# A change to a kernel

A Trainium2 kernel in Tile for eight cores. Each change is traced through the code before it is run; then its result is given, and at the end why.

## The inputs

From the reference program:

~~~python
kernel_name = 'mk_recurrent_d1_jaxref_r8_89405d'
_drawn_inputs = setup_float32
def setup_float32(seed: int=0):
    np.random.seed(seed)
    _w = jnp.asarray
    def _L0_attn_setup():
        import jax, jax.numpy as jnp
        import numpy as np
        D = 128
        H = 16
        DH = D // H
        key = jax.random.key(0)
        ks = jax.random.split(key, 7)
        s = 0.02
        return {'z': jax.random.normal(ks[0], (8, 128, D), dtype=jnp.float32), 'ln_w': jnp.ones((D,), dtype=jnp.float32), 'ln_b': jnp.zeros((D,), dtype=jnp.float32), 'W_qkv': jax.random.normal(ks[1], (D, 3 * D), dtype=jnp.float32) * s, 'b_qkv': jnp.zeros((3 * D,), dtype=jnp.float32), 'W_proj': jax.random.normal(ks[2], (D, D), dtype=jnp.float32) * s, 'b_proj': jnp.zeros((D,), dtype=jnp.float32)}
    _L0_attn_in = _L0_attn_setup()
    def _L0_ffn_setup():
        import jax, jax.numpy as jnp
        import numpy as np
        from jax import lax
        D = 128
        H = 512
        E = 8
        TOPK = 2
        key = jax.random.key(0)
        ks = jax.random.split(key, 7)
        s = 0.02
        return {'x': jax.random.normal(ks[0], (2, 256, D), dtype=jnp.float32), 'W1': jax.random.normal(ks[1], (E, D, H), dtype=jnp.float32) * s, 'b1': jnp.zeros((E, H), dtype=jnp.float32), 'W2': jax.random.normal(ks[2], (E, H, D), dtype=jnp.float32) * s, 'b2': jnp.zeros((E, D), dtype=jnp.float32), 'Wr': jax.random.normal(ks[3], (D, E), dtype=jnp.float32) * s, 'br': jnp.zeros((E,), dtype=jnp.float32)}
    _L0_ffn_in = _L0_ffn_setup()
    _d = {'L0_attn_z': _L0_attn_in['z'], 'L0_attn_ln_w': _L0_attn_in['ln_w'], 'L0_attn_ln_b': _L0_attn_in['ln_b'], 'L0_attn_W_qkv': _L0_attn_in['W_qkv'], 'L0_attn_b_qkv': _L0_attn_in['b_qkv'], 'L0_attn_W_proj': _L0_attn_in['W_proj'], 'L0_attn_b_proj': _L0_attn_in['b_proj'], 'L0_ffn_W1': _L0_ffn_in['W1'], 'L0_ffn_b1': _L0_ffn_in['b1'], 'L0_ffn_W2': _L0_ffn_in['W2'], 'L0_ffn_b2': _L0_ffn_in['b2'], 'L0_ffn_Wr': _L0_ffn_in['Wr'], 'L0_ffn_br': _L0_ffn_in['br']}
    _x0 = _d['L0_attn_z']
    _d['L0_attn_z'] = jax.random.normal(jax.random.fold_in(jax.random.key(0), 1), (4, 1024, 128), dtype=_x0.dtype)
    del _x0
    return _d
def setup_float32(seed=0):
    import zlib
    import numpy as np
    out = dict(_drawn_inputs(seed))
    spreads = {'L0_attn_ln_w': (1.0, 0.6),
     'L0_attn_ln_b': (0.0, 0.8),
     'L0_attn_b_qkv': (0.0, 0.8),
     'L0_attn_b_proj': (0.0, 0.8),
     'L0_ffn_b1': (0.0, 0.8),
     'L0_ffn_b2': (0.0, 0.1),
     'L0_ffn_br': (0.0, 0.1)}
    factors = {'L0_attn_W_qkv': 8.0, 'L0_attn_W_proj': 8.0, 'L0_ffn_W1': 2.961, 'L0_ffn_W2': 2.671}
    for name, (base, spread) in spreads.items():
        noise = np.random.default_rng([zlib.crc32(name.encode()), seed]).standard_normal(out[name].shape)
        drawn = base * np.exp(spread * noise) if base else spread * noise
        out[name] = jnp.asarray(drawn.astype(out[name].dtype))
    for name, factor in factors.items():
        out[name] = (out[name] * factor).astype(out[name].dtype)
    return out
def setup_inputs():
    return {k: jnp.asarray(v).astype(jnp.bfloat16) for k, v in setup_float32(0).items()}
~~~

## The kernel

This version passes the check below. Parts that the changes do not touch are left out, as marked.

~~~python
import math
from contextlib import ExitStack
import concourse.bass as bass
import concourse.tile as tile
from concourse import mybir
from concourse.libnrt import (
    PhysicalAddress,
    get_dma_mask_from_physical,
    logical_to_physical_core_id,
)
FP32 = mybir.dt.float32
BF16 = mybir.dt.bfloat16
I32 = mybir.dt.int32
I16 = mybir.dt.int16
# ... lines 15 to 17 left out
P = 128
D = 128
H = 16
DH = 8
E = 8
HID = 512
EPS = 1e-5
LOG2E = 1.4426950408889634
QSCALE = 128.0 * LOG2E / math.sqrt(DH)
EXP_SCALE = math.log(2.0) / 128.0
EXP_STEPS = (0, 43, 85)
EXP_W = (331 / 1024, 259.5 / 1024, 206 / 1024)
# ... lines 30 to 35 stand in the diff
    nc = tc.nc
    out = outs[0]
    z = ins["L0_attn_z"]
    ET = mybir.EngineType
    pid = nc.sync.partition_id()
    half = nc.sync.snap(pid % 2)
    off_own = half * 512
    off_oth = 512 - half * 512
    ctx = ExitStack()
    order_ctx = ExitStack()
# ... lines 46 to 56 stand in the diff
    w1last = const.tile([P, E, HID], BF16, name="w1last")
    w1 = const.tile([P, E, HID], BF16, name="w1")
    w2 = const.tile([P, E, 4, D], BF16, name="w2")
    wqkv = const.tile([P, 3 * D], BF16, name="wqkv")
    wp = const.tile([P, D], BF16, name="wp")
    wr = const.tile([P, E], BF16, name="wr")
    b2 = const.tile([E, D], BF16, name="b2")
# ... lines 64 to 66 left out
    bqk = const.tile([1, 2 * D], BF16, name="bqk")
    bpb = const.tile([P, D], BF16, name="bpb")
    brb = const.tile([P, E], BF16, name="brb")
    W1 = ins["L0_ffn_W1"]
    W2 = ins["L0_ffn_W2"]
    row = lambda ap: ap.rearrange("(o c) -> o c", o=1)
    col = lambda ap: ap.rearrange("(p o) -> p o", o=1)
    nc.sync.dma_start(out=xall[:, 0:4, :], in_=z[0, bass.ds(off_own, 512), :].rearrange("(p n) d -> p n d", n=4))
    nc.sync.dma_start(out=xall[:, 4:8, :], in_=z[0, bass.ds(off_oth, 512), :].rearrange("(p n) d -> p n d", n=4))
    def load_w1(eng, e0, e1):
        eng.dma_start(out=w1raw[:, e0:e1, :], in_=W1[e0:e1].rearrange("e d h -> d e h"))
        eng.dma_start(out=w1last[0:127, e0:e1, :],
                      in_=W1[e0:e1, 127, :].rearrange("(o e) h -> o e h", o=1).broadcast_to([127, e1 - e0, HID]))
    def load_w2(eng, e0, e1):
        eng.dma_start(out=w2[:, e0:e1], in_=W2[e0:e1].rearrange("e (p c) d -> p e c d", c=4))
    nc.scalar.preload_act_table(ACT.Sqrt)
    nc.scalar.dma_start(out=wr[:], in_=ins["L0_ffn_Wr"][:, :])
    nc.scalar.dma_start(out=brb[:], in_=row(ins["L0_ffn_br"]).broadcast_to([P, E]))
    nc.scalar.dma_start(out=lnw[:], in_=col(ins["L0_attn_ln_w"]))
    nc.scalar.dma_start(out=lnb[:], in_=col(ins["L0_attn_ln_b"]))
    nc.scalar.dma_start(out=bqk[:], in_=row(ins["L0_attn_b_qkv"][0:2 * D]))
    load_w1(nc.sync, 0, 2)
    nc.sync.dma_start(out=w1[127:128], in_=ins["L0_ffn_b1"].rearrange("(o e) h -> o e h", o=1))
    nc.sync.dma_start(out=wqkv[:], in_=ins["L0_attn_W_qkv"][:, :])
    load_w1(nc.sync, 2, 4)
    nc.sync.dma_start(out=b2[:], in_=ins["L0_ffn_b2"][:, :])
# ... lines 93 to 96 left out
    nc.sync.dma_start(out=wp[:], in_=ins["L0_attn_W_proj"][:, :])
    nc.sync.dma_start(out=bv[:], in_=col(ins["L0_attn_b_qkv"][2 * D:3 * D]))
    nc.sync.dma_start(out=bpb[:], in_=row(ins["L0_attn_b_proj"]).broadcast_to([P, D]))
    def zeros(shape, name, eng=None):
        n = math.prod(shape[1:])
        t = const.tile([shape[0], n // 2], FP32, name=name)
        (eng or nc.gpsimd).memset(t[:], 0.0)
        return t[:].bitcast(BF16)
    warm = const.tile([P, 512], BF16, name="warm")
    nc.vector.memset(warm[:], 0.0)
    vaugs = [nc_v.rearrange("p (c h r) -> p c h r", c=8, h=H)
             for nc_v in [zeros([P, 8 * H * 32], "vaug0", nc.vector)]]
    ident = zeros([P, P], "ident")
    nc.gpsimd.affine_select(out=ident, in_=ident, compare_op=ALU.not_equal, fill=1.0,
                            base=0, pattern=[[-1, P]], channel_multiplier=1)
# ... lines 112 to 115 left out
    wqp = zeros([P, 256], "wqp").rearrange("p (t b r) -> p t b r", t=2, b=8)
    wkp = zeros([P, 256], "wkp").rearrange("p (t b r) -> p t b r", t=2, b=8)
# ... lines 118 to 120 left out
    one = const.tile([1, 1], BF16, name="one")
# ... lines 122 to 124 left out
    sel = zeros([P, P], "sel")
    blk = const.tile([P, 8], FP32, name="blk")
    nc.vector.tensor_reduce(out=blk[:], in_=ident.rearrange("p (b r) -> p b r", b=8), axis=AX.X, op=ALU.add)
    nc.vector.tensor_scalar(out=sel.rearrange("p (b r) -> p b r", b=8)[:, :, 8], in0=blk[:], scalar1=-0.5, scalar2=None,
                            op0=ALU.mult)
    qmask = const.tile([P, 4], FP32, name="qmask")
    nc.vector.tensor_add(qmask[:], blk[:, 0:4], blk[:, 4:8])
    sel18 = const.tile([P, 2, 9], BF16, name="sel18")
    idq = ident.rearrange("p (jj ci r) -> p jj ci r", jj=2, ci=2)
    nc.gpsimd.tensor_add(sel18[:], idq[:, :, 0, 0:9], idq[:, :, 1, 0:9])
    vaug = vaugs[0]
    for i in range(len(EXP_W)):
        vaugs.append(const.tile([P, 8, H, 9], BF16, name=f"vaug{i + 1}"))
    nc.gpsimd.memset(vaug[:, :, :, 8:9], 1.0)
    zp = const.tile([P, 8, D], BF16, name="zp")
    xnT = const.tile([P, 512], BF16, name="xnT")
    xT = const.tile([P, 512], BF16, name="xT")
    znT = const.tile([P, 1024], BF16, name="znT")
    lnw32 = const.tile([P, 2], FP32, name="lnw32")
    rst = const.tile([P, 2, 8], FP32, name="rst")
    mv = const.tile([P, 8, 2], FP32, name="mv")
    vv = const.tile([P, 2, 8], FP32, name="vv")
    mean = mv[:, :, 0]
    bn = const.tile([P, 8, 6], FP32, name="bn")
    sq = const.tile([P, 2, 4], FP32, name="sq")
    def stats(n0, n1):
        for n in range(n0, n1):
            nc.vector.bn_stats(out=bn[:, n, :], in_=xall[:, n, :])
    def aggr(n0, n1):
        for n in range(n0, n1):
            nc.vector.bn_aggr(out=mv[:, n, :], in_=bn[:, n, :])
        nc.vector.tensor_scalar(out=vv[:, 0, n0:n1], in0=mv[:, n0:n1, 1], scalar1=EPS, scalar2=None, op0=ALU.add)
        nc.vector.tensor_scalar(out=vv[:, 1, n0:n1], in0=mv[:, n0:n1, 1], scalar1=1.0 + EPS, scalar2=EPS * EPS,
                                op0=ALU.mult, op1=ALU.add)
    def w1_less_last(eng, e0, e1):
        eng.tensor_sub(w1[0:127, e0:e1, :], w1raw[0:127, e0:e1, :], w1last[0:127, e0:e1, :])
    def apply(n):
        nc.vector.tensor_scalar(out=zp[:, n, :], in0=xall[:, n, :], scalar1=mv[:, n, 0:1],
                                scalar2=rst[:, 1, n:n + 1], op0=ALU.subtract, op1=ALU.mult)
    def transpose4(src, n0):
        tp = psA.tile([P, 512], BF16, name="tp", tag="av")
        for n in range(4):
# ... lines 167 to 173 stand in the diff
    tpx = transpose4(xall, 0)
    warm_up(8)
    stats(0, 4)
    aggr(0, 4)
    nc.scalar.activation(sq[:], vv[:, :, 0:4], ACT.Sqrt)
    nc.scalar.preload_act_table(ACT.Gelu)
    stats(4, 6)
    nc.vector.reciprocal(rst[:, :, 0:4], sq[:])
    for n in range(4):
        nc.vector.tensor_scalar(
            out=xn[:, n, 0:127], in0=xall[:, n, 0:127], scalar1=mv[:, n, 0:1],
            scalar2=rst[:, 0, n:n + 1], op0=ALU.subtract, op1=ALU.mult)
    tp = psA.tile([P, 512], BF16, name="tp", tag="av")
    for n in range(4):
        nc.tensor.transpose(tp[:, n * P:(n + 1) * P], xn[:, n, :], ident)
    bcol = const.tile([P, 4], FP32, name="bcol")
# ... lines 190 to 194 left out
    yacc = const.tile([P, 4, D], FP32, name="yacc")
    qp = const.tile([P, 2, 4, 512], BF16, name="qp")
    kp = const.tile([P, 2, 1024], BF16, name="kp")
    w1v = w1[:].rearrange("p e (h c) -> p e c h", c=4)
    def zn_half(hf):
        tp = transpose4(zp, hf * 4)
        nc.vector.tensor_scalar(out=znT[:, hf * 512:(hf + 1) * 512], in0=tp[:], scalar1=lnw32[:, 0:1],
                                scalar2=lnw32[:, 1:2], op0=ALU.mult, op1=ALU.add)
    def router():
        nc.vector.tensor_copy(swr[:], rps[:, 4, :])
        yield
        per_tok = lambda ap: ap.broadcast_to([P, 4, E])
        per_exp = lambda t: t[:].rearrange("p (o e) -> p o e", o=1).broadcast_to([P, 4, E])
        nc.vector.tensor_mul(lg[:], per_exp(swr), per_tok(mv[:, 0:4, 0:1]))
# ... lines 209 to 211 left out
        nc.vector.tensor_mul(lg[:], lg[:], per_tok(rst[:, 0, 0:4].rearrange("p (n o) -> p n o", o=1)))
# ... lines 213 to 215 left out
        top8 = work.tile([P, 4, 8], FP32, name="top8", tag="top8")
        for n in range(4):
            nc.vector.max(out=top8[:, n, :], in_=lg[:, n, :])
        msk = work.tile([P, 4, E], FP32, name="msk", tag="msk")
        ex = work.tile([P, 4, E], FP32, name="ex", tag="ex")
        yield
        nc.vector.tensor_sub(ex[:], lg[:], top8[:, :, 0:1].broadcast_to([P, 4, E]))
        nc.vector.tensor_tensor(out=msk[:], in0=lg[:], in1=top8[:, :, 1:2].broadcast_to([P, 4, E]), op=ALU.is_ge)
        th = work.tile([P, 4, E], FP32, name="th", tag="th")
# ... lines 225 to 243 left out
    def b2_term():
        nc.vector.tensor_copy(wtb[:], wts[:])
        tp2 = psA.tile([E, 512], BF16, name="tp2", tag="av")
# ... lines 247 to 249 left out
        yps = psA.tile([P, 4, D], FP32, name="yps", tag="av")
        for n in range(4):
            nc.tensor.matmul(yps[:, n, :], lhsT=wT[:, n * P:(n + 1) * P], rhs=b2[:], start=(n == 0), stop=True,
                             skip_group_check=True)
        yw = ywp.tile([P, 4, D], FP32, name="yw", tag="yw")
        nc.vector.tensor_copy(yw[:], yps[:])
        nc.gpsimd.tensor_add(yacc[:], yacc[:], yw[:])
    def qk_bias():
        bcol_ps = psA.tile([P, 4], FP32, name="bcol_ps", tag="av")
        for i, (bp_) in enumerate((bqp, bkp)):
# ... lines 260 to 262 left out
        nc.vector.tensor_copy(bcol[:], bcol_ps[:])
    class Gelu:
        def __init__(self, e, cp, hts):
            self.e, self.cp, self.hts = e, cp, hts
            self.lag = 1
        def fill(self):
            self.ps = psS.tile([P, 1024], FP32, name="hp", tag="S")
            for ci in range(2):
                c = self.cp * 2 + ci
                sl = self.ps[:, ci * 512:(ci + 1) * 512]
                nc.tensor.matmul(sl, lhsT=w1v[:, self.e, c, :], rhs=xnT[:], start=True, stop=True)
        def act(self):
            ht = htp.tile([P, 1024], BF16, name="ht", tag="ht")
            nc.scalar.activation(ht[:], self.ps[:], ACT.Gelu)
            self.hts[self.cp] = ht
        def use(self):
            if self.cp == 0:
                return
            e, hts = self.e, self.hts
            yps = psA.tile([P, 4, D], FP32, name="yps", tag="av")
            for n in range(4):
                for c in range(4):
                    nc.tensor.matmul(yps[:, n, :],
                                     lhsT=hts[c // 2][:, (c % 2) * 512 + n * P:(c % 2) * 512 + (n + 1) * P],
                                     rhs=w2[:, e, c, :], start=(n == 0 and c == 0), stop=(c == 3),
                                     skip_group_check=True)
            yw = ywp.tile([P, 4, D], FP32, name="yw", tag="yw") if e else yacc
            nc.vector.tensor_mul(yw[:], yps[:], wts[:, :, e:e + 1].broadcast_to([P, 4, D]))
            if e:
# ... lines 292 to 386 stand in the diff
            start = key not in att.av
            if start:
                att.av[key] = psA.tile([P, 2, 256], FP32, name="av", tag="av")
                att.left[key] = 8
            av = att.av[key]
            for t, (v, p) in enumerate(self.terms):
                for jj in range(2):
                    h = self.t * 8 + jj * 4 + self.i
                    for ci in range(2):
                        r = 32 * (jj * 2 + ci)
# ... lines 397 to 414 stand in the diff
                    for hp in range(2):
                        nc.tensor.matmul(self.ps[:, n, head(g, hp):head(g, hp) + 5:4, :],
                                         lhsT=self.att.ot[:, g, hp, n * P:(n + 1) * P],
                                         rhs=sel18[:].rearrange("p h r -> p (h r)"), start=not self.started, stop=True,
                                         skip_group_check=True)
                        self.started = True
        def fill(self):
            self.alloc()
            self.sums(range(4))
        def act(self):
            rd = self.att.rden
            n0 = self.qb * 2
            nc.vector.reciprocal(rd[:, n0:n0 + 2, :], self.ps[:, :, :, 8])
            self.on = work.tile([P, 2, D], BF16, name="on", tag="on")
            for n in range(2):
                nc.vector.tensor_tensor(out=self.on[:, n].rearrange("p (h r) -> p h r", h=H), in0=self.ps[:, n, :, 0:8],
                                        in1=rd[:, n0 + n].rearrange("p (h o) -> p h o", o=1).broadcast_to([P, H, 8]),
                                        op=ALU.mult)
        def use(self):
            pass
        def turn(self):
            self.tp = psA.tile([P, 256], BF16, name="tp", tag="av")
# ... lines 437 to 446 stand in the diff
                                 stop=True, skip_group_check=True)
        def combine(self):
            tmp = work.tile([P, 2, D], FP32, name="tmp", tag="tmp")
# ... lines 450 to 485 stand in the diff
    nm = const.tile([P, 4], FP32, name="nm")
    mine = const.tile([P, 4, D], BF16, name="mine")
    def make_crow():
# ... lines 489 to 505 stand in the diff
    att = Att(qp, rden)
    gelus = [Gelu(e, cp, hts) for e, hts in enumerate([{} for _ in range(E)]) for cp in range(2)]
    def setup():
        nc.gpsimd.tensor_copy(wqp[:, :, :, 0:8], wqkv[:, 0:128].rearrange("p (t b r) -> p t b r", t=2, b=8))
        nc.gpsimd.tensor_copy(wkp[:, :, :, 0:8], wqkv[:, 128:256].rearrange("p (t b r) -> p t b r", t=2, b=8))
        nc.gpsimd.tensor_copy(bqp[:, :, :, 0:8], bqk[:, 0:128].rearrange("p (t b r) -> p t b r", t=2, b=8))
# ... lines 512 to 514 left out
    nc.scalar.copy(xT[:], tpx[:])
    rps = psA.tile([P, 5, E], FP32, name="rps", tag="av")
# ... lines 517 to 521 left out
    after = nc.vector.tensor_copy(xnT[:], tp[:])
    aggr(4, 8)
    w1_less_last(nc.vector, 1, 2)
    pow_ = nc.gpsimd.tensor_tensor(out=rst[:, 1, 4:8], in0=vv[:, 1, 4:8], in1=mhalf[:], op=ALU.pow)
    setup()
    fill_ins = [lambda: w1_less_last(nc.vector, 2, 3)]
    fill_ins += [lambda n=n: apply(n) for n in range(4)]
    fill_ins += [lambda: nc.vector.tensor_copy(lnw32[:, 0:1], lnw[:]), lambda: nc.vector.tensor_copy(lnw32[:, 1:2], lnb[:])]
    fill_ins += [lambda n=n: apply(n) for n in range(4, 7)]
    fill_ins += [lambda: zn_half(0), lambda: apply(7), qk_bias, lambda: w1_less_last(nc.vector, 3, 4), lambda: zn_half(1)]
# ... lines 532 to 538 stand in the diff
            fill_ins.pop(0)()
# ... lines 540 to 565 stand in the diff
    nc.vector.tensor_scalar(out=ok[:], in0=rsmall, scalar1=1.0 / DEN_HI, scalar2=None, op0=ALU.is_ge)
    nc.vector.scalar_tensor_tensor(out=ok[:], in0=rsmall, scalar=1.0 / DEN_LO, in1=ok[:], op0=ALU.is_le, op1=ALU.mult)
    nc.vector.tensor_reduce(out=nbadp[:], in_=ok[:], axis=AX.X, op=ALU.min)
    badb = const.tile([P, 1], BF16, name="badb")
    nc.vector.tensor_scalar(out=badb[:], in0=nbadp[:], scalar1=-1.0, scalar2=1.0, op0=ALU.mult, op1=ALU.add)
    bps = psS.tile([1, 1], FP32, name="bps", tag="S")
    nc.tensor.matmul(bps[:], lhsT=badb[:], rhs=onesb[:, 0:1], start=True, stop=True)
    s1.combine()
    badi = const.tile([1, 1], I32, name="badi")
    nc.vector.tensor_copy(badi[:], bps[:])
    nbad = nc.values_load(badi[:], engines=[ET.PE, ET.Activation, ET.DVE], min_val=0, max_val=P)
    with tc.If(nbad != 0):
        smax = const.tile([P, 4, 2, P], BF16, name="smax")
        qm = const.tile([P, 2, 4, 512], BF16, name="qm")
        rden2 = const.tile([P, 4, H], FP32, name="rden2")
        noshift = const.tile([P, 1], FP32, name="noshift")
        nc.vector.memset(smax[:], 0.0)
        shr = psA.tile([P, 1], FP32, name="shr", tag="av")
        nc.tensor.matmul(shr[:], lhsT=sel, rhs=onesb[:, 0:1], start=True, stop=True)
        nc.vector.tensor_scalar(out=noshift[:], in0=shr[:], scalar1=0.0, scalar2=None, op0=ALU.is_equal)
        nc.vector.tensor_scalar(out=qm[:].rearrange("p t i c -> p (t i c)"), in0=qp[:].rearrange("p t i c -> p (t i c)"),
                                scalar1=noshift[:, 0:1], scalar2=None, op0=ALU.mult)
        for n in range(4):
            for t in range(2):
                for b in range(8):
                    r = b // 4 * 64
                    sp = psS.tile([P, 1024], FP32, name="sp", tag="S")
                    for i in range(2):
                        nc.tensor.matmul(sp[:, i * 512:(i + 1) * 512], lhsT=qm[r:r + 64, t, b % 4, n * P:(n + 1) * P],
                                         rhs=kp[r:r + 64, t, i * 512:(i + 1) * 512], start=True, stop=True)
                    mx = work.tile([P, 1], FP32, name="mx", tag="mx")
                    nc.vector.tensor_reduce(out=mx[:], in_=sp[:], axis=AX.X, op=ALU.max)
                    nc.vector.tensor_scalar(out=smax[:, n, t, 16 * b + 8:16 * b + 9], in0=mx[:], scalar1=-1.0,
                                            scalar2=None, op0=ALU.mult)
        for t in range(2):
            tp = psA.tile([P, 512], BF16, name="tp", tag="av")
            for n in range(4):
                nc.tensor.transpose(tp[:, n * P:(n + 1) * P], smax[:, n, t, :], ident)
            for i in range(4):
                nc.vector.scalar_tensor_tensor(out=qm[:, t, i, :], in0=tp[:], scalar=qmask[:, i:i + 1], in1=qm[:, t, i, :],
# ... lines 606 to 617 stand in the diff
        for arm in tc.SwitchCoreId([ET.Pool], n=256):
            r = arm.logical % 8
            phys = logical_to_physical_core_id(arm.logical - r, arm.node_id_4, trn_type="TRN2")
            pa = PhysicalAddress.from_phys(phys)
            if r == 0:
# ... lines 623 to 639 left out
    ctx.close()
~~~

## The check

Each version is built for the chip and then run in the instruction-level simulator with its race detector on. The run must end, and the outputs must be finite and agree with the reference within bounds. A version can fail by a data race, a semaphore race, a deadlock, NaN or inf, wrong values, a read of memory that it has not written, or a refusal by the build. The simulator fills memory that was never written with NaN and refuses most reads of bytes that still belong to an earlier tile. Tile gives a tile its slot at its first write; tiles of one tag take their slots in the order in which the code first writes them, while other ready work may be reordered; a deadlock over slots is found when the kernel is built.

## Change 1, to the kernel above

~~~diff
--- before.py
+++ after.py
@@ -30,6 +30,170 @@
 EXP_BIAS = 127 * 128
 DEN_LO = 1e-30
 DEN_HI = 1e33
+def plan(prm, pool_from=10.0, njobs=64):
+    ACT, DVH, FILL, HALF, USE, SW = 0.904, 0.6, 0.262, 0.131, 0.131, 0.109
+    NE = njobs // 8
+    t = {"pe": 0.0, "act": 0.0, "dve": 0.0, "pool": pool_from}
+    ev = []
+    afree, dfree = [0.0, 0.0], [0.0, 0.0]
+    nxt = 0
+    dj, dh = None, 0
+    ready, use_cnt, used, seen = [], 0, {}, set()
+    alloc, avfree, ot, extra = [], {}, {}, {}
+    dq = []
+    mode = "f"
+    summed = summed2 = False
+    def on(e, start, dur, what):
+        s = max(t[e], start)
+        t[e] = s + dur
+        ev.append((s, len(ev), e, what))
+        return s + dur
+    def flush(limit):
+        while dq:
+            dq.sort(key=lambda x: x[0])
+            if max(t["dve"], dq[0][0]) >= limit:
+                break
+            r, d, w, after = dq.pop(0)
+            after(on("dve", r, d, w))
+    def av_ok(g):
+        if g in alloc:
+            return True
+        if alloc and alloc[-1] != g - 1:
+            return False
+        return len(alloc) < 2 or avfree.get(alloc[-2], 1e9) <= now
+    while use_cnt < njobs:
+        now = t["pe"]
+        flush(now)
+        ready.sort(key=lambda r: r[2])
+        cand = [r for r in ready if r[0] <= now and av_ok(r[2] // 8)
+                and (r[1] == 0 or (r[2] // 8, r[2] % 2) in used)]
+        fills = []
+        ia = min(range(2), key=lambda i: afree[i])
+        idv = min(range(2), key=lambda i: dfree[i])
+        if dj is not None:
+            if dfree[idv] <= now:
+                fills.append((t["dve"], "d"))
+        elif nxt < njobs - prm["tail"] and dfree[idv] <= now:
+            k = nxt
+            dveload = t["dve"] + sum(x[1] for x in dq)
+            if (k // 8, k % 2) in seen and dveload - now < prm["dslack"]:
+                fills.append((t["dve"] + 0.0, "d"))
+        if nxt < njobs and afree[ia] <= now:
+            fills.append((t["act"] - prm["abias"], "a"))
+        if not summed and all(ot.get(g, 1e9) <= now for g in range(4)) and dfree[idv] <= now and dj is None:
+            fills.append((now + 0.3, "s"))
+        fills.sort()
+        urgent = fills and fills[0][0] - now < prm["urg"]
+        do = None
+        if mode == "u":
+            do = "use" if cand and not urgent else ("fill" if fills else ("use" if cand else None))
+        else:
+            if fills:
+                do = "fill"
+            elif cand:
+                nf = min([x for x in afree + dfree if x > now] or [1e9])
+                if len(cand) >= prm["batch"] or nf - now > prm["wait"]:
+                    do = "use"
+        if do is None:
+            if not summed2 and nxt == njobs and dj is None and ot.get(NE - 2, 1e9) <= now:
+                do = "sum2"
+            elif extra.get("turn", 1e9) <= now:
+                do = "turn"
+            elif extra.get("proj", 1e9) <= now:
+                do = "proj"
+        if do == "fill":
+            kind = fills[0][1]
+            sw = SW if mode == "u" else 0
+            mode = "f"
+            if kind == "a":
+                k = nxt
+                nxt += 1
+                seen.add((k // 8, k % 2))
+                e = on("pe", now, FILL + sw, ("fill", k, ia))
+                a = on("act", e + 0.2, ACT, ("act", k))
+                afree[ia] = a + 0.1
+                ready.append([a + 0.1, 0, k, 1])
+            elif kind == "d":
+                if dj is None:
+                    dj, dh = nxt, 0
+                    nxt += 1
+                e = on("pe", now, HALF + sw, ("half", dj, dh, idv))
+                flush(max(t["dve"], e + 0.2))
+                d = on("dve", e + 0.2, DVH, ("dve", dj, dh))
+                dfree[idv] = d + 0.1
+                dh += 1
+                if dh == 2:
+                    k = dj
+                    dj = None
+                    done = []
+                    cell = {"n": 0, "t": 0}
+                    def fin(x, k=k, cell=cell):
+                        cell["n"] += 1
+                        cell["t"] = max(cell["t"], x)
+                        if cell["n"] == 2:
+                            ready.append([cell["t"] + 0.1, 1, k, 3])
+                    for i in (2, 1):
+                        p = max(t["pool"], d + 0.155) + 1.003
+                        if p - d < prm["plim"] and (i == 2 or prm["both"]):
+                            fin(on("pool", d + 0.155, 1.003, ("copy", k, i)))
+                        else:
+                            dq.append((d, 0.335, ("copy", k, i), fin))
+            else:
+                e = on("pe", now, 0.8 + sw, ("sum", idv))
+                summed = True
+                def after(x, idv=idv):
+                    dfree[idv] = x + 0.1
+                    extra["turn"] = x + 0.1
+                dfree[idv] = 1e9
+                dq.append((e + 0.2, 0.67, ("sumact",), after))
+        elif do == "use":
+            r = cand[0]
+            ready.remove(r)
+            k, g = r[2], r[2] // 8
+            if g not in alloc:
+                alloc.append(g)
+            sw = SW if mode != "u" else 0
+            mode = "u"
+            e = on("pe", now, USE * r[3] + sw, ("use", k))
+            used[(g, k % 2)] = 1
+            used[g] = used.get(g, 0) + 1
+            use_cnt += 1
+            if used[g] == 8 and g != NE - 1:
+                def after(x, g=g):
+                    avfree[g] = x + 0.1
+                    ot[g] = x + 0.1
+                dq.append((e + 0.2, 0.6, ("av", g), after))
+        elif do == "sum2":
+            summed2 = True
+            mode = "f"
+            on("pe", now, 0.6, ("sum2",))
+        elif do == "turn":
+            extra.pop("turn")
+            mode = "f"
+            e = on("pe", now, 0.25, ("turn",))
+            dq.append((e + 0.2, 0.36, ("onT",), lambda x: extra.__setitem__("proj", x + 0.1)))
+        elif do == "proj":
+            extra.pop("proj")
+            mode = "f"
+            e = on("pe", now, 0.25, ("proj",))
+            dq.append((e + 0.2, 0.75, ("combine",), lambda x: None))
+        else:
+            times = [r[0] for r in ready] + afree + dfree + list(avfree.values()) + list(ot.values()) + list(extra.values())
+            times += [t["dve"]]
+            times = [x for x in times if now < x < 1e8]
+            if dq:
+                times.append(max(t["dve"], min(x[0] for x in dq)) + 1e-3)
+                times = [x for x in times if x > now]
+            if not times:
+                flush(1e9)
+                raise RuntimeError(("stuck", now, nxt, use_cnt, dj))
+            t["pe"] = min(times)
+            flush(t["pe"] + 1e-6)
+    flush(1e9)
+    return sorted(ev)
+POOL_FROM = 14.0
+GATE_AT = 5.0
+PLAN = dict(batch=3, urg=0.2, wait=0.4, dslack=1.8, abias=0.3, plim=2.5, both=1, tail=4)
 def input_shard_spec():
     return {"L0_attn_z": (("core_a", "core_b"), None, None)}
 def kernel(tc, ins, outs):
@@ -46,11 +210,12 @@
     order_ctx.enter_context(tc.manual_schedule(engines={ET.PE, ET.Activation, ET.DVE, ET.Pool}))
     const = ctx.enter_context(tc.tile_pool(name="const", bufs=1))
     work = ctx.enter_context(tc.tile_pool(name="work", bufs=2))
-    ptp = ctx.enter_context(tc.tile_pool(name="ptp", bufs=6))
-    utp = ctx.enter_context(tc.tile_pool(name="utp", bufs=4))
+    ptp = ctx.enter_context(tc.tile_pool(name="ptp", bufs=9))
+    utp = ctx.enter_context(tc.tile_pool(name="utp", bufs=6))
     ywp = ctx.enter_context(tc.tile_pool(name="ywp", bufs=4))
     htp = ctx.enter_context(tc.tile_pool(name="htp", bufs=10))
-    psS = ctx.enter_context(tc.tile_pool(name="psS", bufs=3, space=bass.MemoryType.PSUM))
+    psS = ctx.enter_context(tc.tile_pool(name="psS", bufs=2, space=bass.MemoryType.PSUM))
+    psH = ctx.enter_context(tc.tile_pool(name="psH", bufs=2, space=bass.MemoryType.PSUM))
     psA = ctx.enter_context(tc.tile_pool(name="psA", bufs=2, space=bass.MemoryType.PSUM))
     xall = const.tile([P, 8, D], BF16, name="xall")
     w1raw = const.tile([P, E, HID], BF16, name="w1raw")
@@ -167,7 +332,7 @@
             nc.tensor.transpose(tp[:, n * P:(n + 1) * P], src[:, n0 + n, :], ident)
         return tp
     def warm_up(n):
-        ps = psS.tile([P, 512], FP32, name="wps", tag="S")
+        ps = psH.tile([P, 512], FP32, name="wps", tag="H")
         for _ in range(n):
             nc.tensor.matmul(ps[:], lhsT=warm[:, 0:P], rhs=warm[:], start=True, stop=True)
     warm_up(8)
@@ -292,95 +457,80 @@
                 nc.gpsimd.tensor_add(yacc[:], yacc[:], yw[:])
             if e == 1:
                 b2_term()
-    class KJob:
-        def __init__(self, g):
-            self.g = g
-        def fill(self):
-            self.ps = psS.tile([P, 1024], FP32, name="kps", tag="S")
-            for i in range(2):
-                nc.tensor.matmul(self.ps[:, i * 512:(i + 1) * 512], lhsT=wkp[:, self.g].rearrange("p b r -> p (b r)"),
-                                 rhs=znT[:, i * 512:(i + 1) * 512], start=True, stop=True)
-        def act(self):
-            nc.vector.tensor_scalar(out=kp[:, self.g, :], in0=self.ps[:], scalar1=bcol[:, 2 + self.g:3 + self.g],
+    def k_job(t):
+        for i in range(2):
+            ps = psH.tile([P, 512], FP32, name="kps", tag="H")
+            nc.tensor.matmul(ps[:], lhsT=wkp[:, t].rearrange("p b r -> p (b r)"), rhs=znT[:, i * 512:(i + 1) * 512],
+                             start=True, stop=True)
+            nc.vector.tensor_scalar(out=kp[:, t, i * 512:(i + 1) * 512], in0=ps[:], scalar1=bcol[:, 2 + t:3 + t],
                                     scalar2=None, op0=ALU.add)
-        def use(self):
-            pass
-    class QJob:
-        def fill(self):
-            self.ps = psS.tile([P, 1024], FP32, name="qps", tag="S")
-            for t in range(2):
-                nc.tensor.matmul(self.ps[:, t * 512:(t + 1) * 512], lhsT=wqp[:, t].rearrange("p b r -> p (b r)"),
-                                 rhs=znT[:, 0:512], start=True, stop=False, skip_group_check=True)
-        def act(self):
-            self.qs = []
-            for t in range(2):
-                qs = work.tile([P, 512], BF16, name="qs", tag="qs")
-                nc.scalar.activation(qs[:], self.ps[:, t * 512:(t + 1) * 512], ACT.Square, bias=bcol[:, t:t + 1])
-                self.qs.append(qs)
-        def post(self):
-            for t in range(2):
-                sl = self.ps[:, t * 512:(t + 1) * 512]
-                nc.tensor.matmul(sl, lhsT=sel, rhs=self.qs[t][:], start=False, stop=True, skip_group_check=True)
-                qf = work.tile([P, 512], BF16, name="qf", tag="qf")
-                nc.vector.tensor_scalar(out=qf[:], in0=sl, scalar1=bcol[:, t:t + 1], scalar2=QSCALE,
-                                        op0=ALU.add, op1=ALU.mult)
-                for i in range(4):
-                    (nc.gpsimd if i % 2 else nc.vector).tensor_scalar(
-                        out=qp[:, t, i, :], in0=qf[:], scalar1=qmask[:, i:i + 1], scalar2=1.0, op0=ALU.mult,
-                        op1=ALU.mult)
-        def use(self):
-            pass
-    class VJob:
-        def fill(self):
-            self.ps = psS.tile([P, 1024], FP32, name="vps", tag="S")
-            for c in range(8):
-                nc.tensor.matmul(self.ps[:, c * P:(c + 1) * P], lhsT=znT[:, c * P:(c + 1) * P],
-                                 rhs=wqkv[:, 256:384], start=(c % 4 == 0), stop=True, skip_group_check=True)
-        def act(self):
-            nc.vector.tensor_copy(vaug[:, :, :, 0:8], self.ps[:].rearrange("p (c h r) -> p c h r", c=8, h=H))
-            for i, w in enumerate(EXP_W):
-                nc.gpsimd.tensor_scalar(out=vaugs[i + 1][:], in0=vaug[:, :, :, 0:9], scalar1=w, scalar2=1.0,
+    def q_job(t):
+        ps = psH.tile([P, 512], FP32, name="qps", tag="H")
+        nc.tensor.matmul(ps[:], lhsT=wqp[:, t].rearrange("p b r -> p (b r)"), rhs=znT[:, 0:512], start=True, stop=False,
+                         skip_group_check=True)
+        qs = work.tile([P, 512], BF16, name="qs", tag="qs")
+        nc.scalar.activation(qs[:], ps[:], ACT.Square, bias=bcol[:, t:t + 1])
+        nc.tensor.matmul(ps[:], lhsT=sel, rhs=qs[:], start=False, stop=True, skip_group_check=True)
+        qf = work.tile([P, 512], BF16, name="qf", tag="qf")
+        nc.vector.tensor_scalar(out=qf[:], in0=ps[:], scalar1=bcol[:, t:t + 1], scalar2=QSCALE, op0=ALU.add, op1=ALU.mult)
+        for i in range(4):
+            (nc.gpsimd if i % 2 else nc.vector).tensor_scalar(
+                out=qp[:, t, i, :], in0=qf[:], scalar1=qmask[:, i:i + 1], scalar2=1.0, op0=ALU.mult, op1=ALU.mult)
+    def v_job(i):
+        ps = psH.tile([P, 512], FP32, name="vps", tag="H")
+        for c in range(4):
+            nc.tensor.matmul(ps[:, c * P:(c + 1) * P], lhsT=znT[:, (4 * i + c) * P:(4 * i + c + 1) * P],
+                             rhs=wqkv[:, 256:384], start=(c == 0), stop=True, skip_group_check=True)
+        nc.vector.tensor_copy(vaug[:, 4 * i:4 * i + 4, :, 0:8], ps[:].rearrange("p (c h r) -> p c h r", c=4, h=H))
+        if i == 1:
+            for n, w in enumerate(EXP_W):
+                nc.gpsimd.tensor_scalar(out=vaugs[n + 1][:], in0=vaug[:, :, :, 0:9], scalar1=w, scalar2=1.0,
                                         op0=ALU.mult, op1=ALU.mult)
-        def use(self):
-            pass
     class Att:
         def __init__(self, qt, rden):
             self.qt, self.rden = qt, rden
             self.av = {}
             self.left = {}
             self.ot = const.tile([P, 4, 2, 256], BF16, name="ot", tag="ot")
-        def jobs(self, qb, on_dve=()):
-            return [ExpJob(self, qb, g, cp, hp, (g * 8 + cp * 2 + hp) in on_dve)
-                    for g in range(4) for cp in range(4) for hp in range(2)]
+        def jobs(self, qb):
+            return [ExpJob(self, qb, g, cp, hp) for g in range(4) for cp in range(4) for hp in range(2)]
     def head(g, hp):
         return g // 2 * 8 + g % 2 * 2 + hp
     class ExpJob:
-        def __init__(self, att, qb, g, cp, hp, dve):
-            self.att, self.qb, self.g, self.cp, self.hp, self.dve = att, qb, g, cp, hp, dve
-            self.lag = 3 if dve else 0
+        def __init__(self, att, qb, g, cp, hp):
+            self.att, self.qb, self.g, self.cp, self.hp = att, qb, g, cp, hp
             self.t, self.i = g // 2, g % 2 * 2 + hp
+        def scores(self, out, ci):
+            c = self.cp * 2 + ci
+            for jj in range(2):
+                r = 64 * jj
+                nc.tensor.matmul(out(jj), lhsT=kp[r:r + 64, self.t, c * P:(c + 1) * P],
+                                 rhs=self.att.qt[r:r + 64, self.t, self.i, self.qb * 256:(self.qb + 1) * 256],
+                                 start=True, stop=True)
         def fill(self):
             self.ps = psS.tile([P, 2, 2, 256], FP32, name="S", tag="S")
             for ci in range(2):
-                c = self.cp * 2 + ci
-                for jj in range(2):
-                    r = 64 * jj
-                    nc.tensor.matmul(self.ps[:, jj, ci, :], lhsT=kp[r:r + 64, self.t, c * P:(c + 1) * P],
-                                     rhs=self.att.qt[r:r + 64, self.t, self.i, self.qb * 256:(self.qb + 1) * 256],
-                                     start=True, stop=True)
+                self.scores(lambda jj: self.ps[:, jj, ci, :], ci)
         def act(self):
-            if self.dve:
-                u = utp.tile([P, 3, 2, 2, 256], I16, name="u", tag="u")
-                nc.vector.tensor_scalar(out=u[:, 0], in0=self.ps[:], scalar1=EXP_BIAS, scalar2=0.0, op0=ALU.add,
-                                        op1=ALU.max)
-                for i in range(1, 3):
-                    nc.vector.tensor_scalar(out=u[:, i], in0=u[:, 0], scalar1=float(EXP_STEPS[i]), scalar2=None,
-                                            op0=ALU.add)
-                self.terms = [(vaugs[i + 1][:], u[:, i].bitcast(BF16)) for i in range(3)]
+            pt = ptp.tile([P, 2, 2, 256], BF16, name="pt", tag="pt")
+            nc.scalar.activation(pt[:], self.ps[:], ACT.Exp, scale=EXP_SCALE)
+            self.terms = [(vaug, pt)]
+        def half(self, ci):
+            self.ph = psH.tile([P, 2, 256], FP32, name="hs", tag="H")
+            self.scores(lambda jj: self.ph[:, jj, :], ci)
+        def dve(self, ci):
+            if ci == 0:
+                self.u = utp.tile([P, 3, 2, 2, 256], I16, name="u", tag="u")
+                self.terms = [(vaugs[i + 1][:], self.u[:, i].bitcast(BF16)) for i in range(3)]
+            nc.vector.tensor_scalar(out=self.u[:, 0, :, ci], in0=self.ph[:], scalar1=EXP_BIAS, scalar2=0.0, op0=ALU.add,
+                                    op1=ALU.max)
+        def copy(self, i, engine):
+            if engine == "pool":
+                nc.gpsimd.tensor_scalar(out=self.u[:, i], in0=self.u[:, 0], scalar1=1.0, scalar2=float(EXP_STEPS[i]),
+                                        op0=ALU.mult, op1=ALU.add)
             else:
-                pt = ptp.tile([P, 2, 2, 256], BF16, name="pt", tag="pt")
-                nc.scalar.activation(pt[:], self.ps[:], ACT.Exp, scale=EXP_SCALE)
-                self.terms = [(vaug, pt)]
+                nc.vector.tensor_scalar(out=self.u[:, i], in0=self.u[:, 0], scalar1=float(EXP_STEPS[i]), scalar2=None,
+                                        op0=ALU.add)
         def use(self):
             att, cp, hp, g = self.att, self.cp, self.hp, self.g
             key = (self.qb, g)
@@ -397,18 +547,20 @@
                         nc.tensor.matmul(av[r:r + v.shape[-1], hp, :], lhsT=v[:, cp * 2 + ci, h, :], rhs=p[:, jj, ci, :],
                                          start=(start and t == 0), stop=True, skip_group_check=True)
             att.left[key] -= 1
-            if att.left[key] == 0:
-                if self.qb == 1 and g == 3:
-                    nc.scalar.copy(att.ot[:, g, 0], av[:, 0])
-                    nc.vector.tensor_copy(att.ot[:, g, 1], av[:, 1])
-                else:
-                    nc.vector.tensor_copy(att.ot[:, g], av[:])
+        def out(self):
+            att, g, av = self.att, self.g, self.att.av[self.qb, self.g]
+            assert att.left[self.qb, g] == 0
+            if self.qb == 1 and g == 3:
+                nc.scalar.copy(att.ot[:, g, 0], av[:, 0])
+                nc.vector.tensor_copy(att.ot[:, g, 1], av[:, 1])
+            else:
+                nc.vector.tensor_copy(att.ot[:, g], av[:])
     class SumJob:
         def __init__(self, att, qb):
             self.att, self.qb = att, qb
             self.started = False
         def alloc(self):
-            self.ps = psS.tile([P, 2, H, 9], FP32, name="os", tag="S")
+            self.ps = psH.tile([P, 2, H, 9], FP32, name="os", tag="H")
         def sums(self, gs):
             for n in range(2):
                 for g in gs:
@@ -437,10 +589,11 @@
             self.onT = work.tile([P, 256], BF16, name="onT", tag="onT")
             for n in range(2):
                 nc.tensor.transpose(self.tp[:, n * P:(n + 1) * P], self.on[:, n, :], ident)
-        def project(self, eng):
+        def back(self, eng):
             for n in range(2):
                 sl = slice(n * P, (n + 1) * P)
                 (nc.scalar.copy if eng == "act" else nc.vector.tensor_copy)(self.onT[:, sl], self.tp[:, sl])
+        def project(self):
             self.fps = psA.tile([P, 2, D], FP32, name="fps", tag="av")
             for n in range(2):
                 nc.tensor.matmul(self.fps[:, n, :], lhsT=self.onT[:, n * P:(n + 1) * P], rhs=wp[:], start=(n == 0),
@@ -450,36 +603,6 @@
             s = slice(self.qb * 2, self.qb * 2 + 2)
             nc.vector.tensor_mul(tmp[:], self.fps[:], gate[:, s])
             nc.vector.tensor_add(mine[:, s], tmp[:], base[:, s])
-    def run(jobs, filled=0):
-        n = len(jobs)
-        late = []
-        for k in range(filled, min(3, n)):
-            jobs[k].fill()
-        for k in range(0, n + 6, 2):
-            for m in (k, k + 1):
-                if m < n:
-                    jobs[m].act()
-                    late.append((m + getattr(jobs[m], "lag", 0), jobs[m]))
-            for m in (k, k + 1):
-                if m < n and hasattr(jobs[m], "post"):
-                    jobs[m].post()
-                if m + 3 < n:
-                    jobs[m + 3].fill()
-            for m, job in sorted((x for x in late if x[0] <= k), key=lambda x: getattr(x[1], "lag", 0)):
-                job.use()
-            late = [x for x in late if x[0] > k]
-        assert not late
-    class Do:
-        def __init__(self, *fns, early=False):
-            self.fns, self.early = fns, early
-        def fill(self):
-            pass
-        def act(self):
-            for f in self.fns if self.early else ():
-                f()
-        def use(self):
-            for f in () if self.early else self.fns:
-                f()
     crow = const.tile([P, D], FP32, name="crow")
     gate = const.tile([P, 4, D], FP32, name="gate")
     base = const.tile([P, 4, D], FP32, name="base")
@@ -489,17 +612,17 @@
         cps = psA.tile([P, D], FP32, name="cps", tag="av")
         nc.tensor.matmul(cps[:], lhsT=bv[:].broadcast_to([P, P]), rhs=wp[:], start=True, stop=True)
         nc.vector.tensor_add(crow[:], cps[:], bpb[:])
+    def make_base():
+        nc.vector.scalar_tensor_tensor(out=nm[:], in0=mv[:, 0:4, 0], scalar=-1.0, in1=rst[:, 0, 0:4], op0=ALU.mult,
+                                       op1=ALU.mult)
+        for n in range(4):
+            nc.gpsimd.tensor_scalar(out=base[:, n, :], in0=xall[:, n, :], scalar1=rst[:, 0, n:n + 1],
+                                    scalar2=nm[:, n:n + 1], op0=ALU.mult, op1=ALU.add)
+        nc.gpsimd.tensor_add(base[:], base[:], crow[:].rearrange("p (o d) -> p o d", o=1).broadcast_to([P, 4, D]))
     def make_gate():
         nc.scalar.activation(gate[:], yacc[:], ACT.Tanh, scale=0.5)
         nc.gpsimd.tensor_scalar(out=gate[:], in0=gate[:], scalar1=0.5, scalar2=0.5, op0=ALU.mult, op1=ALU.add)
-        ins = nc.gpsimd.tensor_mul(gate[:], gate[:], yacc[:])
-        nc.vector.scalar_tensor_tensor(out=nm[:], in0=mv[:, 0:4, 0], scalar=-1.0, in1=rst[:, 0, 0:4], op0=ALU.mult,
-                                       op1=ALU.mult)
-        with tc.issue_after(ins.ins):
-            for n in range(4):
-                nc.gpsimd.tensor_scalar(out=base[:, n, :], in0=xall[:, n, :], scalar1=rst[:, 0, n:n + 1],
-                                        scalar2=nm[:, n:n + 1], op0=ALU.mult, op1=ALU.add)
-        nc.gpsimd.tensor_add(base[:], base[:], crow[:].rearrange("p (o d) -> p o d", o=1).broadcast_to([P, 4, D]))
+        nc.gpsimd.tensor_mul(gate[:], gate[:], yacc[:])
         nc.gpsimd.tensor_mul(base[:], base[:], gate[:])
         nc.gpsimd.tensor_add(base[:], base[:], xall[:, 0:4, :])
     rden = const.tile([P, 4, H], FP32, name="rden")
@@ -532,7 +655,6 @@
     order_ctx.close()
     gelus[0].fill()
     gelus[1].fill()
-    gelus[2].fill()
     order_ctx.enter_context(tc.manual_schedule(engines={ET.DVE}))
     for _ in router():
         if fill_ins:
@@ -540,26 +662,52 @@
     for f in fill_ins:
         f()
     order_ctx.close()
-    order = [gelus[0], gelus[1], gelus[2], gelus[3], gelus[4], VJob(), gelus[5], KJob(0), gelus[6], gelus[7], QJob(),
-             gelus[8], gelus[9], gelus[10], KJob(1), gelus[11], gelus[12], gelus[13], gelus[14], gelus[15],
-             Do(make_crow)]
-    on_dve = [k for k in range(32) if k % 10 in (2, 5, 8)]
-    e0 = att.jobs(0, on_dve)
-    e1 = att.jobs(1, on_dve)
+    sides = {1: [lambda: v_job(0)], 2: [lambda: v_job(1)], 3: [lambda: k_job(0)], 5: [lambda: q_job(0)], 7: [lambda: k_job(1)],
+             9: [lambda: q_job(1)]}
+    for k, job in enumerate(gelus):
+        job.act()
+        if k + 2 < len(gelus):
+            gelus[k + 2].fill()
+        for f in sides.get(k, ()):
+            f()
+        if k % 2 == 0 and k:
+            gelus[k - 1].use()
+    make_crow()
+    gelus[-1].use()
     s0 = SumJob(att, 0)
     s1 = SumJob(att, 1)
-    exps = e0[:3] + [Do(make_gate)] + e0[3:]
-    exps += e1[:8] + [s0] + e1[8:11] + [Do(s0.turn)] + e1[11:14] + [Do(lambda: s0.project("dve"))]
-    exps += e1[14:15] + [Do(s0.combine)] + e1[15:30] + [Do(s1.alloc, lambda: s1.sums(range(3)))] + e1[30:]
-    run(order, filled=3)
+    jobs = att.jobs(0) + att.jobs(1)
     pe_ctx = ExitStack()
-    pe_ctx.enter_context(tc.manual_schedule(engines={ET.PE}))
-    run(exps)
+    pe_ctx.enter_context(tc.manual_schedule(engines={ET.PE, ET.Activation, ET.DVE, ET.Pool}))
+    make_base()
+    gated = False
+    for start, _, engine, (kind, *a) in plan(PLAN, POOL_FROM):
+        if start > GATE_AT and not gated:
+            make_gate()
+            gated = True
+        if kind in ("fill", "act", "use"):
+            getattr(jobs[a[0]], kind)()
+        elif kind in ("half", "dve"):
+            getattr(jobs[a[0]], kind)(a[1])
+        elif kind == "copy":
+            jobs[a[0]].copy(a[1], engine)
+        elif kind == "av":
+            jobs[a[0] * 8].out()
+        elif kind == "sum":
+            s0.fill()
+        elif kind == "sum2":
+            s1.alloc()
+            s1.sums(range(3))
+        else:
+            {"sumact": s0.act, "turn": s0.turn, "onT": lambda: s0.back("dve"), "proj": s0.project,
+             "combine": s0.combine}[kind]()
+    jobs[-1].out()
     pe_ctx.close()
     s1.sums([3])
     s1.act()
     s1.turn()
-    s1.project("act")
+    s1.back("act")
+    s1.project()
     ok = const.tile([P, 4 * H], FP32, name="ok")
     rsmall = rden[:].rearrange("p n h -> p (n h)")
     nbadp = const.tile([P, 1], FP32, name="nbadp")
@@ -606,12 +754,18 @@
                                                op0=ALU.mult, op1=ALU.add)
         att2 = Att(qm, rden2)
         for qb in range(2):
-            run(att2.jobs(qb))
+            for job in att2.jobs(qb):
+                job.fill()
+                job.act()
+                job.use()
+                if att2.left[qb, job.g] == 0:
+                    job.out()
             s2 = SumJob(att2, qb)
             s2.fill()
             s2.act()
             s2.turn()
-            s2.project("dve")
+            s2.back("dve")
+            s2.project()
             s2.combine()
     every = [const.tile([P, 7, 2, D], BF16, name=f"every{i}") for i in range(2)]
     with tc.collective(replica_groups=[list(range(8))], shared_outs=[e[:] for e in every], sems=2) as cc:
~~~

### Trace

1. The diff in order.
 - `plan()` is a Python model that emits (start, index, engine, what) events, with `POOL_FROM`, `GATE_AT` and `PLAN`.
 - Pools: `ptp` 6 to 9, `utp` 4 to 6, `psS` 3 to 2, new `psH` with 2.
 - `warm_up` moves to tag "H".
 - KJob, QJob and VJob become `k_job`, `q_job`, `v_job` on [P,512] "H" tiles.
 - ExpJob gains `scores`, `half`, `dve`, `copy`, and `out` is split from `use`.
 - SumJob's `os` moves to "H"; `project` splits into `back` and `project`.
 - `run` and `Do` go; `make_base` is split from `make_gate`.
 - `gelus[2].fill()` goes, and a new gelu loop with `sides` comes in.
 - The exp phase is emitted from `plan` under a manual schedule of PE, Activation, DVE and Pool.
 - The `tc.If` body runs its jobs one by one.

2. PSUM space. An "S" tile is 1024 fp32 = 4 KiB = 2 banks, so `psS` takes 4. An "H" tile is 512 fp32 = 1 bank, so `psH` takes 2. `psA` takes 2. The sum is 8, the number the Trainium skill's PSUM page gives. `os` is 2*16*9*4 = 1152 bytes, inside one bank.

3. SBUF space. `pt` is 2 KiB, so 3 more are 6 KiB; `u` is 3*1024*2 = 6 KiB, so 2 more are 12 KiB. Printed large tiles per partition: weights about 33 KiB, vaugs 14.75, activations and their transposes about 11, `qp`/`kp`/`ot` 16, `gate`/`base`/`yacc`/`mine`/`crow` 7.5, `smax`/`qm` 10, `every` 7, ht 20, pt 18, u 36, yw 8, work near 10. That is near 195 of about 208 KiB. Left-out declarations prevent a full sum; nothing printed exceeds the limit.

4. Gelu loop. k=0: `gelus[0].act()` frees an S slot, then `gelus[2].fill()` takes it. k=2: act 2, fill 4, `v_job(1)`, `gelus[1].use()` with both hts of expert 0 written. k=14: act 14, no fill, `gelus[13].use()`. Last: act 15, `make_crow()`, `gelus[-1].use()`. All eight experts are used. `vaugs[1..3]` are scaled after `v_job(1)`, when all 8 chunks stand, and column 8 was set to 1.0 earlier. `k_job` covers t=0 and 1, `q_job` t=0 and 1, all before any exp fill. No reader lacks a writer.

5. `q_job` accumulates `sel` onto the same "H" tile with `start=False` after `start=True`. Does another group clear its bits? The tile owns its bank, so no other `first_mm` reaches it until release.

6. DVE terms write 9 partitions of a quadrant, ACT terms write 32. Could a DVE job be first in an av half, leaving partitions 9 to 31 unwritten? `cand` demands `r[1] == 0 or (r[2] // 8, r[2] % 2) in used`, and k%2 is hp. The fill side demands `(k // 8, k % 2) in seen`. An ACT job is therefore first for each hp.

7. New operands. The copy on Pool reads and writes SBUF `u` only; the PSUM reads stay on DVE and ACT. `self.u[:, 0, :, ci]` is [P,2,256], matching `ph`. Each event starts after its producer's planned end, so the sorted emission never reads an attribute not yet set, and `assert att.left[...] == 0` holds, since "av" is queued after the eighth use.

8. H and S slots inside the plan: `afree` has two entries and `dfree` two, as the pools do. "sum" marks `dfree[idv] = 1e9` until `sumact`. "sum2" is not counted, but it comes when `nxt == njobs` and `dj is None`, so no later half competes. These two tags are modelled.

9. Inside the plan, tag "av" of `psA`, bufs=2, is used by three things: av in `use`, tp in `turn`, fps in `project`. The model's only guard is `av_ok`: `len(alloc) < 2 or avfree.get(alloc[-2], 1e9) <= now`. That lets two groups' avs be live at once and gives both slots to av. "turn" and "proj" are chosen by `extra.get("turn", 1e9) <= now` and `extra.get("proj", 1e9) <= now` only, with no test on live avs. Can two avs be live at one of them?

10. Estimated timeline. ACT finishes one job per 0.904. DVE needs 1.2 plus copies per job, about 1.9 before Pool helps (from about 12.5) and near 1.5 after. Together that is 1.6 to 1.7 jobs per unit, so a group of 8 lasts about 4.6. An ACT job is usable about 1.3 after its fill; a DVE job needs two halves and two copies behind backlog (`dslack` 1.8), about 3 to 4. Group g+1's first ACT use therefore comes well before group g's last DVE use and its 0.6 evacuation, so two avs are live for roughly 2 of each 4.6.

11. Let T be the evacuation of group 3, the end of the overlap of 3 and 4. "sum" starts near T+0.3, lasts 0.8, then +0.2, `sumact` 0.67, +0.1: "turn" at T+2.1 or later, more with DVE backlog. Then turn 0.25, +0.2, onT 0.36, +0.1: "proj" at T+3 or later. The overlap of groups 4 and 5 starts around T+2.3 and lasts until around T+4.6. At least one of turn and proj thus tends to fall while av 4 and av 5 are both live.

12. Consequence in that case. PE is in the manual schedule, so its queue holds [turn or proj] ahead of the remaining uses of group 4. tp or fps needs a "psA" slot; both are held, and av 4 is freed only by `jobs[32].out()`, which needs those later uses. PE waits for itself through DVE: a slot cycle. The old lists put `Do(s0.turn)` and the project step after fixed positions of `e1`, at e1[11] and e1[14], inside group 5 with group 4 finished; that placement is gone.

13. A milder form: turn with only av 4 live takes the second slot, then group 5's first use must wait for onT. `flush(max(t["dve"], e + 0.2))` breaks when DVE is behind, so later dve halves may go before onT while their PE halves stand behind that use. That is another cycle.

14. `ot` is shared by both qb: av of group 4 writes `ot[:, 0]`. Is "sum" ahead of it? Nothing in the plan states it, but T+0.3 comes before group 4's last use by the estimate, so values are probably safe.

15. pt and u slots are also absent from the model. By the backlog limits about 4 u and 5 or so pt are outstanding, under 6 and 9.

16. Forecast: dataflow, banks and flags hold. The heaviest fault is the unmodelled turn/proj allocation in "av", which by estimated times closes a slot cycle that the build finds. The exact plan was estimated, not executed, so a lucky placement remains possible.

Verdict before the run: it deadlocks (chance of passing: 36 in 100).

### Result

The version failed with a data race.

~~~text
concourse.bass_interp.WorkerRaceCondition: Worker process crashed during simulation: 1 (exit code 1), 2 (exit code 1), 3 (exit code 1), 4 (exit code 1), 5 (exit code 1), 6 (exit code 1), 7 (exit code 1), 8 (exit code 1)
Worker 1 raised bass_rust.PsumBankConflict: PSUM bank conflict (core 0): PE WRITE(hs_687) and the earlier PE WRITE(hs_687) both use PSUM bank 5, partitions 0-31, and nothing orders them: the earlier instruction is PE instruction #470 and engine PE is only synchronized with PE instructions through #418. PSUM collision: two Tensor Engine matmuls from different row tiles (stationary operands at SBUF partitions 0 and 64, tiling mode 64x128) write the same PSUM bank quadrant (partitions 0-127 and 0-127) without ordering. The PE array runs different row tiles of one tiling mode concurrently; on trn2 [cut]
Prior Instruction I-688 :  PE Matmult out=[dt.float32@hs_687_set:[[512, 128], [1, 256]]] in=[dt.bfloat16@qp_267_set:[[4096, 64], [1, 256]], dt.bfloat16@kp_268_set+256:[[2048, 64], [1, 128]]] start_tensor_calc=True stop_tensor_calc=True tile_size=(64, 128) tile_position=(0, 0) ldweights=False  layer=timed_kernel
Current Instruction I-689 :  PE Matmult out=[dt.float32@hs_687_set+256:[[512, 128], [1, 256]]] in=[dt.bfloat16@qp_267_set+262144:[[4096, 64], [1, 256]], dt.bfloat16@kp_268_set+131328:[[2048, 64], [1, 128]]] start_tensor_calc=True stop_tensor_calc=True tile_size=(64, 128) tile_position=(64, 0) ldweights=False  update:S[PE_88]+=2 layer=timed_kernel
Prior Instruction Traceback:
File "kernel.py", line 691, in kernel
getattr(jobs[a[0]], kind)(a[1])
File "kernel.py", line 520, in half
self.scores(lambda jj: self.ph[:, jj, :], ci)
File "kernel.py", line 507, in scores
nc.tensor.matmul(out(jj), lhsT=kp[r:r + 64, self.t, c * P:(c + 1) * P],
~~~

## Trying a fix

The message names two PE writes to `hs_687`, I-688 with `tile_position=(0, 0)` and I-689 with `(64, 0)`, in PSUM bank 5. `half(ci)` allocates `[P, 2, 256]` fp32: 2*256*4 = 2048 bytes, one bank. For one `ci`, `scores` runs `jj` 0 and 1, whose operands start at `r = 64 * jj`, so two row tiles write that bank with only queue order between them. In `fill`, `jj` is the outer 2 KiB dimension, so each row tile has its own bank. The change's `ph` line set the fault off. A repair must give each bank one row tile. Two-bank halves in two buffers would exceed the eight banks now all taken; splitting a job by `jj` instead of `ci` needs no space. The other printed K=64 site, `sp`, already uses one `r` per tile.

~~~diff
--- before.py
+++ after.py
@@ -501,27 +501,28 @@
             self.att, self.qb, self.g, self.cp, self.hp = att, qb, g, cp, hp
             self.t, self.i = g // 2, g % 2 * 2 + hp
-        def scores(self, out, ci):
+        def score(self, out, ci, jj):
             c = self.cp * 2 + ci
-            for jj in range(2):
-                r = 64 * jj
-                nc.tensor.matmul(out(jj), lhsT=kp[r:r + 64, self.t, c * P:(c + 1) * P],
-                                 rhs=self.att.qt[r:r + 64, self.t, self.i, self.qb * 256:(self.qb + 1) * 256],
-                                 start=True, stop=True)
+            r = 64 * jj
+            nc.tensor.matmul(out, lhsT=kp[r:r + 64, self.t, c * P:(c + 1) * P],
+                             rhs=self.att.qt[r:r + 64, self.t, self.i, self.qb * 256:(self.qb + 1) * 256],
+                             start=True, stop=True)
         def fill(self):
             self.ps = psS.tile([P, 2, 2, 256], FP32, name="S", tag="S")
             for ci in range(2):
-                self.scores(lambda jj: self.ps[:, jj, ci, :], ci)
+                for jj in range(2):
+                    self.score(self.ps[:, jj, ci, :], ci, jj)
         def act(self):
             pt = ptp.tile([P, 2, 2, 256], BF16, name="pt", tag="pt")
             nc.scalar.activation(pt[:], self.ps[:], ACT.Exp, scale=EXP_SCALE)
             self.terms = [(vaug, pt)]
-        def half(self, ci):
+        def half(self, jj):
             self.ph = psH.tile([P, 2, 256], FP32, name="hs", tag="H")
-            self.scores(lambda jj: self.ph[:, jj, :], ci)
-        def dve(self, ci):
-            if ci == 0:
+            for ci in range(2):
+                self.score(self.ph[:, ci, :], ci, jj)
+        def dve(self, jj):
+            if jj == 0:
                 self.u = utp.tile([P, 3, 2, 2, 256], I16, name="u", tag="u")
                 self.terms = [(vaugs[i + 1][:], self.u[:, i].bitcast(BF16)) for i in range(3)]
-            nc.vector.tensor_scalar(out=self.u[:, 0, :, ci], in0=self.ph[:], scalar1=EXP_BIAS, scalar2=0.0, op0=ALU.add,
+            nc.vector.tensor_scalar(out=self.u[:, 0, jj], in0=self.ph[:], scalar1=EXP_BIAS, scalar2=0.0, op0=ALU.add,
                                     op1=ALU.max)
         def copy(self, i, engine):
~~~

Each H bank now receives one row tile per half, and its reuse waits for the DVE read. `u[:, 0, jj]` holds both `ci` blocks in the order `use` reads, so values stand. Instruction counts, tile sizes and first-write order stay as they were, and that order already got through the build. The remaining risk is a fault later in the planned phase, which this run never reached, such as group 4 rewriting `ot` before `sum`; the estimated times speak against it. Chance of passing: 80 in 100.

The patched version gave wrong values.

~~~text
AssertionError: relative error 3.757594e-01 > 2e-2
assert 0.3757594452346692 < 0.02
~~~

### A second try, on top of the first

The PSUM conflict is gone; a second fault that it hid now shows. The message gives only a relative error, 0.376 against 0.02. In the plan, a first half ends at `e` on PE and its `dve` event starts no sooner than `e + 0.2`. With the other `dfree` slot free and PE still filling, the second half starts at `e`. The sorted events then read half(0), half(1), dve(0), dve(1). The change's `half` stores both tiles in one attribute, `self.ph`, so dve(0) reads the second tile: `u[:, 0, 0]` gets the scores of `jj` 1, and half(0)'s tile is never read. Step 7 weighed only attributes not yet set. The repair must keep one tile per half. Holding the plan back would alter the change's overlap. Printed `ps` and `tp` are not overwritten before their reader.

~~~diff
--- before.py
+++ after.py
@@ -501,4 +501,5 @@
             self.att, self.qb, self.g, self.cp, self.hp = att, qb, g, cp, hp
             self.t, self.i = g // 2, g % 2 * 2 + hp
+            self.ph = {}
         def score(self, out, ci, jj):
             c = self.cp * 2 + ci
@@ -517,12 +518,12 @@
             self.terms = [(vaug, pt)]
         def half(self, jj):
-            self.ph = psH.tile([P, 2, 256], FP32, name="hs", tag="H")
+            self.ph[jj] = psH.tile([P, 2, 256], FP32, name="hs", tag="H")
             for ci in range(2):
-                self.score(self.ph[:, ci, :], ci, jj)
+                self.score(self.ph[jj][:, ci, :], ci, jj)
         def dve(self, jj):
             if jj == 0:
                 self.u = utp.tile([P, 3, 2, 2, 256], I16, name="u", tag="u")
                 self.terms = [(vaugs[i + 1][:], self.u[:, i].bitcast(BF16)) for i in range(3)]
-            nc.vector.tensor_scalar(out=self.u[:, 0, jj], in0=self.ph[:], scalar1=EXP_BIAS, scalar2=0.0, op0=ALU.add,
+            nc.vector.tensor_scalar(out=self.u[:, 0, jj], in0=self.ph[jj][:], scalar1=EXP_BIAS, scalar2=0.0, op0=ALU.add,
                                     op1=ALU.max)
         def copy(self, i, engine):
~~~

Each `dve(jj)` now reads the scores of its own half, so both halves of `u` hold the right heads. The first tile now stays live until dve(0), as the plan's two `dfree` entries already assume, so `psH` with 2 buffers should suffice and no space is added. Left over is the chance that group 4 reaches `ot` before `sum`, or that a longer-held slot closes a cycle; neither fits the estimated times. Chance of passing: 87 in 100.

The patched version passed the check.

The run confirms both patches together; the `self.ph` hunk was never run alone, nor was the patched version run on a chip. The patch cures both faults: it adds no wait beyond those for tiles in use and gives up no part of the change except the split by `ci`. The first forecast's "so values stand" was false: `dve(0)` still read the other half's tile. Its "A repair must give each bank one row tile" was too strict: an explicit ordering of the two row tiles would have met the rule as well.

## Why change 1 failed

The rule that decides the first fault is in the message and in the Trainium skill's PSUM page: different row tiles may not write one bank and quadrant at the same time, and in-order issue does not separate them. Before the change the scores of every exp job went through `fill`, whose `jj` step is 512 fp32, one whole bank.

The second fault follows Python's binding. A method that reads `self.ph` gets whatever tile was stored last when it is called, and Tile can only track an access on the tile that it names. A tile never read raises nothing, so only the comparison with the reference shows it. Before the change each job made one `ps` in `fill` and read it in `act`, so nothing could replace it in between.

The first hazard is one of the chip too: that page records error 1004 at four or more columns per matmul, and here there are 256. The second gives wrong values wherever it runs. This kernel on a chip: not run.

The trace in hindsight. Step 7 fell short. It checked "`self.u[:, 0, :, ci]` is [P,2,256], matching `ph`" and the engines that read it, but not the two writes into `ph`. Step 2 counted banks as a total and never asked which `jj` lands in which. Step 16 then said "banks" hold, unchecked. Its "dataflow" did not hold either: step 7 asked whether an attribute is set, not whether it is overwritten. For job 2 the plan starts the halves at 0.524 and 0.655 and `dve` of half 0 at 0.855; the starts alone show it.

The forecast slot cycle of steps 9 to 13 was an estimate. The failing version was built and simulated, and a deadlock over slots is found at the build, so the cycle does not arise with this plan. The patched version passed with the `av_ok` guard untouched and the "turn" and "proj" choices still made without a look at live avs. Step 11's "tends to fall" rested on rough times, where `plan` is deterministic and could have been followed.

To carry over. When a change packs matmul outputs into a smaller PSUM tile, compute for each pair its row tile (start partition of the operands) and its output bank and quadrants: two row tiles of one tiling mode need separate banks, separate quadrants or an explicit ordering. When it also lets a second producer be emitted before the first one's reader, check that each keeps its own tile reference.
